# A change to a kernel

A Trainium2 kernel in raw Bass. Each change is traced through the code before it is run; then its result is given, and at the end why.

## The inputs

From the reference program:

~~~python
kernel_name = 'mk_adaln_d2_jaxref_r8_0e26ff'
~~~

The reference program's inputs, by name, type and shape:

~~~text
L0_attn_x: float32 [4, 1024, 128]
L0_attn_W_in: float32 [128, 512]
L0_attn_b_in: float32 [512]
L0_attn_conv_w: float32 [256, 1, 4]
L0_attn_conv_b: float32 [256]
L0_attn_A: float32 [256, 16]
L0_attn_C: float32 [256, 16]
L0_attn_Dp: float32 [256]
L0_attn_W_out: float32 [256, 128]
L0_attn_b_out: float32 [128]
L0_ffn_w_ln1: float32 [128]
L0_ffn_Wq: float32 [128, 1024]
L0_ffn_Wkva: float32 [128, 48]
L0_ffn_Wkvb: float32 [16, 512]
L0_ffn_Wo: float32 [1024, 128]
L0_ffn_w_ln2: float32 [128]
L0_ffn_Wgate: float32 [128, 8]
L0_ffn_expert_bias: float32 [8]
L0_ffn_Wg: float32 [8, 128, 64]
L0_ffn_Wu: float32 [8, 128, 64]
L0_ffn_Wd: float32 [8, 64, 128]
L0_ffn_sWg: float32 [1, 128, 64]
L0_ffn_sWu: float32 [1, 128, 64]
L0_ffn_sWd: float32 [1, 64, 128]
L0_c: float32 [4, 128]
L0_wmod: float32 [128, 768]
L1_attn_Wd_q_w: float32 [128, 64]
L1_attn_Wd_q_b: float32 [64]
L1_attn_Wu_q_w: float32 [64, 128]
L1_attn_Wu_q_b: float32 [128]
L1_attn_Wq_r_w: float32 [64, 128]
L1_attn_Wq_r_b: float32 [128]
L1_attn_Wk_r_w: float32 [128, 128]
L1_attn_Wk_r_b: float32 [128]
L1_attn_Wd_kv_w: float32 [128, 64]
L1_attn_Wd_kv_b: float32 [64]
L1_attn_Wu_k_w: float32 [64, 128]
L1_attn_Wu_k_b: float32 [128]
L1_attn_Wu_v_w: float32 [64, 128]
L1_attn_Wu_v_b: float32 [128]
L1_attn_Wo_w: float32 [128, 128]
L1_attn_Wo_b: float32 [128]
L1_ffn_Wr: float32 [128, 8]
L1_ffn_W1: float32 [8, 128, 512]
L1_ffn_b1: float32 [8, 512]
L1_ffn_W2: float32 [8, 512, 128]
L1_ffn_b2: float32 [8, 128]
L1_ffn_fw1: float32 [128, 512]
L1_ffn_fb1: float32 [512]
L1_ffn_fw2: float32 [512, 128]
L1_ffn_fb2: float32 [128]
L1_c: float32 [4, 128]
L1_wmod: float32 [128, 768]
~~~

## The kernel

This version passes the check below. Parts that the changes do not touch are left out, as marked.

~~~python
import numpy as np
from contextlib import ExitStack, contextmanager
import concourse.bass as bass
from concourse import mybir
F32 = mybir.dt.float32
BF16 = mybir.dt.bfloat16
ALU = mybir.AluOpType
ACT = mybir.ActivationFunctionType
AX = mybir.AxisListType
B, T, D = 4, 1024, 128
N = B * T
E = 256
# ... lines 13 to 15 left out
NG = H // HG
CH = 512
# ... lines 18 to 20 left out
for _name, _n in (("b_in", 4), ("conv_w", 8), ("conv_b", 2), ("Dp", 2), ("b_out", 1), ("ln1", 1), ("ln2", 1),
# ... lines 22 to 25 left out
class State:
    def vec(self, name, k=0):
        return self.vecs[:, VEC[name][0] + k:VEC[name][0] + k + 1]
def batch(b, c=None):
    return slice(b * T, (b + 1) * T) if c is None else slice(b * T + c * CH, b * T + (c + 1) * CH)
@contextmanager
def stage(nc):
    with ExitStack() as ctx:
        ctx.sems = []
        yield ctx
    if ctx.sems:
        with nc.Block() as block:
            @block.gpsimd
            def _(pool):
                nc.clear_and_free_semaphores(ctx.sems)
def semaphore(nc, ctx, name):
    ctx.sems.append(nc.alloc_semaphore(name))
    return ctx.sems[-1]
def setup(nc, S, A):
    with stage(nc) as ctx:
        cT = ctx.enter_context(nc.sbuf_tensor("cT", [D, 2, B], F32))
        cs = ctx.enter_context(nc.sbuf_tensor("cs", [D, 2, B], F32))
        wm = ctx.enter_context(nc.sbuf_tensor("wm", [D, 2, 6 * D], F32))
# ... lines 49 to 55 stand in the diff
        block = ctx.enter_context(nc.Block())
        @block.sync
        def _(sp):
            sp.dma_start(cT[:, 0, :], A["c0T"]).then_inc(loaded, 16)
            sp.dma_start(cT[:, 1, :], A["c1T"]).then_inc(loaded, 16)
            sp.dma_start(wm[:, 0, :], A["wmod0"]).then_inc(loaded, 16)
            sp.dma_start(wm[:, 1, :], A["wmod1"]).then_inc(loaded, 16)
            sp.dma_start(S.vecs[:, :], A["vecs"]).then_inc(loaded, 16)
            sp.dma_start(S.ident[:, :], A["ident"]).then_inc(loaded, 16)
            sp.dma_start(S.mean_sel[:, :, :], A["mean_sel"].rearrange("p (h q) -> p h q", h=2)).then_inc(loaded, 16)
# ... lines 66 to 72 stand in the diff
            act.activation(cs[:, :, :], cT[:, :, :], ACT.Silu).then_inc(silu_done, 1)
        @block.tensor
        def _(pe):
            pe.wait_ge(silu_done, 1)
            for l in range(2):
                for j in range(6):
                    last = pe.matmul(ps[:, l, j, :], wm[:, l, j * D:(j + 1) * D], cs[:, l, :], start=True, stop=True)
            last.then_inc(mod_ready, 1)
        @block.vector
        def _(dve):
            n = 0
            def link(ins):
                nonlocal n
                n += 1
                ins.then_inc(chain, 1)
# ... lines 88 to 90 left out
            dve.tensor_copy(S.ident_bf[:, :], S.ident[:, :])
            dve.wait_ge(mod_ready, 1)
            link(dve.tensor_copy(S.mod[:, :, :, :], ps[:, :, :, :]))
            for l in range(2):
                for j in (1, 4):
                    link(dve.tensor_scalar_add(S.mod[:, l, j, :], S.mod[:, l, j, :], 1.0))
                for j in (2, 5):
                    g = S.mod[:, l, j, :]
# ... lines 99 to 103 left out
def mean_rows(pe, S, ps, sq, b, c):
    h, q = b // 2, 2 * (b % 2) + c
    return pe.matmul(ps[32 * q:32 * q + 32, 0:CH], S.mean_sel[:, h, :], sq[:, batch(b, c)], start=(h == 0), stop=(h == 1))
# ... lines 107 to 109 left out
def layernorm(nc, S, l, kind):
    shift, scale = 3 * kind, 3 * kind + 1
    with stage(nc) as ctx:
# ... lines 113 to 115 left out
        ps = ctx.enter_context(nc.psum_tensor(f"ps_ln{l}{kind}", [D, N], F32))
        sems = [semaphore(nc, ctx, f"ln{l}{kind}_{x}") for x in
                ("mean", "centered", "squared", "variance", "deviation", "inverted", "spread", "scaled", "shifted")]
        mean, centered, squared, variance, deviation, inverted, spread, scaled, shifted = sems
        block = ctx.enter_context(nc.Block())
        @block.tensor
        def _(pe):
            for b in range(B):
                for c in range(2):
                    last = pe.matmul(ps[:, batch(b, c)], S.mean[:, :], S.xT[:, batch(b, c)], start=True, stop=True)
                last.then_inc(mean, 1)
            for b in range(B):
                pe.wait_ge(squared, b + 1)
                mean_rows(pe, S, ps, sq, b, 0).then_inc(variance, 1)
                mean_rows(pe, S, ps, sq, b, 1).then_inc(variance, 1)
            pe.wait_ge(inverted, 1)
            for h in range(2):
                for q in range(4):
                    last = spread_row(pe, S, ps, rows, h, q)
                last.then_inc(spread, 2)
        @block.scalar
        def _(act):
            for b in range(B):
                act.wait_ge(centered, b + 1)
                act.activation(sq[:, batch(b)], xc[:, batch(b)], ACT.Square).then_inc(squared, 1)
            act.wait_ge(variance, 2 * B)
            act.activation(rows[:, :], ps[:, 0:CH], ACT.Sqrt, bias=S.eps[:, 0:1]).then_inc(deviation, 1)
            for b in range(B):
                act.wait_ge(scaled, b + 1)
                act.activation(S.hT[:, batch(b)], S.hT[:, batch(b)], ACT.Identity,
                               bias=S.mod[:, l, shift, b:b + 1]).then_inc(shifted, 1)
        @block.vector
        def _(dve):
            for b in range(B):
                dve.wait_ge(mean, b + 1)
                dve.tensor_tensor(xc[:, batch(b)], S.xT[:, batch(b)], ps[:, batch(b)], ALU.subtract).then_inc(centered, 1)
            dve.wait_ge(deviation, 1)
            dve.reciprocal(rows[:, :], rows[:, :]).then_inc(inverted, 1)
            for b in range(B):
                dve.wait_ge(spread, b + 1)
                dve.scalar_tensor_tensor(out=S.hT[:, batch(b)], in0=xc[:, batch(b)], scalar=S.mod[:, l, scale, b:b + 1],
                                         in1=ps[:, batch(b)], op0=ALU.mult, op1=ALU.mult).then_inc(scaled, 1)
def rmsnorm(nc, S, src, dst, weight, name):
    with stage(nc) as ctx:
        sq = ctx.enter_context(nc.sbuf_tensor(f"sq_{name}", [D, N], F32))
        rows = ctx.enter_context(nc.sbuf_tensor(f"rows_{name}", [D, CH], F32))
        ps = ctx.enter_context(nc.psum_tensor(f"ps_{name}", [D, N], F32))
        squared, meansq, root, inverted, spread = [semaphore(nc, ctx, f"{name}_{x}") for x in
                                           ("squared", "meansq", "root", "inverted", "spread")]
        block = ctx.enter_context(nc.Block())
        @block.scalar
        def _(act):
            for b in range(B):
                act.activation(sq[:, batch(b)], src[:, batch(b)], ACT.Square).then_inc(squared, 1)
            act.wait_ge(meansq, 2 * B)
            act.activation(rows[:, :], ps[:, 0:CH], ACT.Sqrt, bias=S.eps[:, 0:1]).then_inc(root, 1)
        @block.tensor
        def _(pe):
            for b in range(B):
                pe.wait_ge(squared, b + 1)
                mean_rows(pe, S, ps, sq, b, 0).then_inc(meansq, 1)
                mean_rows(pe, S, ps, sq, b, 1).then_inc(meansq, 1)
            pe.wait_ge(inverted, 1)
            for h in range(2):
                for q in range(4):
                    last = spread_row(pe, S, ps, rows, h, q)
                last.then_inc(spread, 2)
        @block.vector
        def _(dve):
            dve.wait_ge(root, 1)
            dve.reciprocal(rows[:, :], rows[:, :]).then_inc(inverted, 1)
            for b in range(B):
                dve.wait_ge(spread, b + 1)
                dve.scalar_tensor_tensor(out=dst[:, batch(b)], in0=src[:, batch(b)], scalar=S.vec(weight),
                                         in1=ps[:, batch(b)], op0=ALU.mult, op1=ALU.mult)
def recurrent(nc, S, A):
    PAD = 3
    with ExitStack() as outer:
        xconv = outer.enter_context(nc.sbuf_tensor("xconv", [128, 2, N], F32))
        sz = outer.enter_context(nc.sbuf_tensor("sz", [128, 2, N], F32))
        A_sb = outer.enter_context(nc.sbuf_tensor("A_sb", [128, 2, 32], F32))
        CT_sb = outer.enter_context(nc.sbuf_tensor("CT_sb", [128, E], F32))
# ... lines 198 to 216 stand in the diff
                    sp.dma_start(CT_sb[32 * b:32 * b + NS, :], A["CT"]).then_inc(loaded, 16)
                sp.dma_start(Wout_sb[:, :, :], A["W_out"].rearrange("(m p) n -> p m n", p=128)).then_inc(loaded, 16)
                load_latent_weights(sp, S, A)
                sp.wait_ge(loaded, 16 * 6)
            @block.gpsimd
            def _(pool):
                pool.memset(A_sb[:, :, :], 0.0)
                pool.memset(xp[:, :, :, 0:PAD], 0.0)
                pool.memset(CT_sb[:, :], 0.0)
# ... lines 226 to 252 stand in the diff
                for b in range(B):
                    dve.wait_ge(evacuated, 4 * b + 2)
                    for k in range(PAD, -1, -1):
                        for m in range(2):
                            x, w, acc = xp[:, m, b, k:k + T], S.vec("conv_w", 4 * m + k), xconv[:, m, batch(b)]
# ... lines 258 to 383 stand in the diff
    W = S.latent = State()
    W.Wq, W.Wk, W.Wl, W.Wvo = sb("Wq", [D, H, 64]), sb("Wk", [D, 128]), sb("Wl", [D, 16]), sb("Wvo", [128, NG, D])
    W.cos, W.sin, W.one_row, W.mask = sb("cos", [128, T]), sb("sin", [128, T]), sb("one_row", [128, 1]), sb("mask", [128, CH])
    W.WqnT, W.WkvbD, W.Wo = sb("WqnT", [128, NG, D]), sb("WkvbD", [128, NG, D]), sb("Wo", [128, NG, D])
    W.loaded = semaphore(nc, ctx, "l_weights_loaded")
    W.count = 10
def load_latent_weights(sp, S, A):
    W = S.latent
    for to, x in ((W.WqnT, "Wq_nT"), (W.Wo, "Wo0")):
        sp.dma_start(to[:, :, :], A[x].rearrange("(g p) d -> p g d", p=128)).then_inc(W.loaded, 16)
    sp.dma_start(W.WkvbD[:, :, :], A["WkvbD"].rearrange("p (g d) -> p g d", g=NG)).then_inc(W.loaded, 16)
    for to, x in ((W.Wk, "WkA"), (W.Wl, "Wkv_l"), (W.cos, "cosP"), (W.sin, "sinP"), (W.one_row, "one_row"), (W.mask, "mask_wide")):
        sp.dma_start(to[:, :], A[x]).then_inc(W.loaded, 16)
    sp.dma_start(W.Wq[:, :, 32:64], A["Wq_r"].rearrange("d (h r) -> d h r", r=32)).then_inc(W.loaded, 16)
def latent_attention(nc, S, A):
    with stage(nc) as ctx:
        xn = ctx.enter_context(nc.sbuf_tensor("xn0", [D, N], F32))
        rmsnorm(nc, S, S.hT, xn, "ln1", "rms1")
        latent_scores(nc, S, A, xn)
def latent_scores(nc, S, A, xn):
    R, M, KT, NGR = 16, 17, T // 128, B * NG
    NQ, NOB, NB, PR, LEAD, NFIRST = 3, 6, 3, 4, 8, 6
    STEPS = [(c, kt, max(c * CH, kt * 128), (c + 1) * CH - max(c * CH, kt * 128)) for c in range(2) for kt in range(4 * c + 4)]
    NI = len(STEPS)
    FIRST = sum(s[0] == 0 for s in STEPS)
    DIAGONAL = [i for i, (c, kt, q0, _) in enumerate(STEPS) if q0 == kt * 128]
# ... lines 410 to 468 left out
    with stage(nc) as ctx:
        def sb(name, shape, dt=F32):
            return ctx.enter_context(nc.sbuf_tensor("l_" + name, shape, dt))
        def sem(name):
            return semaphore(nc, ctx, "l_" + name)
        W = S.latent
        Wq, Wk, Wl, Wvo, cos, sin, one_row, mask = W.Wq, W.Wk, W.Wl, W.Wvo, W.cos, W.sin, W.one_row, W.mask
        Q = [sb(f"Q{i}", [128, 2, T]) for i in range(NQ)]
        Qh = [sb(f"Qh{i}", [128, 2, T], BF16) for i in range(2)]
        Ql = [sb(f"Ql{i}", [128, 2, T], BF16) for i in range(2)]
        K = [sb(f"K{i}", [128, T]) for i in range(2)]
# ... lines 480 to 492 left out
        ps_t = ctx.enter_context(nc.psum_tensor("l_ps_t", [128, NB, CH], F32))
        ps_o = ctx.enter_context(nc.psum_tensor("l_ps_o", [128, CH], F32))
# ... lines 495 to 504 left out
        block = ctx.enter_context(nc.Block())
# ... lines 506 to 540 left out
        def _(pe):
            def tile(k):
                return ps_t[:, k % NB, :]
            def emit(u):
# ... lines 545 to 577 left out
                else:
                    _, n, p, c = unit
                    h = (n % NG) * HG + 2 * p
                    pe.matmul(tile(t), Wq[:, h:h + 2, :].rearrange("d h r -> d (h r)"),
                              xn[:, batch(n // NG, c)], start=True, stop=True).then_inc(tile_ready, 1)
# ... lines 583 to 649 left out
        def _(act):
            act.wait_ge(absorbed, 1)
            act.activation(Wq[:, :, 0:32], ps_st[0][:, 0, :].rearrange("d (h r) -> d h r", r=32), ACT.Identity).then_inc(absorb_kept, 1)
            act.activation(Wvo[:, :, :].rearrange("p g d -> p (g d)"), ps_st[0][:, 1, :], ACT.Identity).then_inc(absorb_kept, 1)
            def turned(n):
# ... lines 655 to 657 left out
                act.activation(m_row[n % 2][:, :], ps_st[turn_item(n) % 2][0:4 * KT, 0, 0:128], ACT.Identity).then_inc(consumed, 1)
            def keep(n, c):
# ... lines 660 to 662 left out
                act.activation(o[n % NOB][:, c * CH:(c + 1) * CH], ps_o[:, :], ACT.Identity).then_inc(o_kept, 1)
            def halve(u):
# ... lines 665 to 668 left out
                if units[u][0] == "k":
                    act.activation(Kh[x % 2][:, cols], K[x % 2][:, cols], ACT.Identity).then_inc(halved, 1)
                else:
                    act.activation(Qh[x % 2][:, units[u][2], cols], Q[x % NQ][:, units[u][2], cols], ACT.Identity).then_inc(halved, 1)
# ... lines 673 to 693 left out
        def _(pool):
            for b in range(B):
                pool.memset(V[b][:, :, 0:1], 1.0).then_inc(ones_set, 1)
            def rotate(u):
# ... lines 698 to 707 left out
                pool.tensor_tensor(place(u)[0], t1[r % 2][:, :], t2[r % 2][:, :], ALU.add).then_inc(summed, 1)
# ... lines 709 to 744 left out
        def _(dve):
# ... lines 746 to 750 left out
            def take(u):
# ... lines 752 to 754 left out
                if kind == "max":
                    _, n, qt, p, lo, w = unit
                    for a in range(2):
                        ps = ps_t[:, (t + a) % NB, 0:w]
                        to = m_half[:, lo // CH, a, p, qt:qt + 1]
# ... lines 760 to 810 left out
def head_weights(nc, ctx, S, A):
    def sb(name, shape):
        return ctx.enter_context(nc.sbuf_tensor("h_" + name, shape, F32))
    W = S.head = State()
    W.Wd, W.bd, W.Wu, W.Wk, W.Wkv = sb("Wd", [D, 2, 64]), sb("bd", [128, 1]), sb("Wu", [64, 3, D]), sb("Wk", [D, 2, D]), sb("Wkv", [128, 2, D])
    W.Wo, W.bv, W.cos, W.sin = sb("Wo", [128, NG, D]), sb("bv", [128, NG]), sb("cos", [128, T]), sb("sin", [128, T])
    W.loaded = semaphore(nc, ctx, "h_weights_loaded")
    W.count = 15
def load_head_weights(sp, S, A):
    W = S.head
    for to, x in ((W.Wd[:, 0, :], "Wd_q"), (W.Wd[:, 1, :], "Wd_kv"), (W.bd[0:64, :], "bd_q"), (W.bd[64:128, :], "bd_kv"),
                  (W.Wu[:, 0, :], "Wq_r1"), (W.Wu[:, 1, :], "Wq_r1s"), (W.Wu[:, 2, :], "Wu_q"), (W.Wk[:, 0, :], "Wk_r1"),
                  (W.Wk[:, 1, :], "Wk_r1s"), (W.Wkv[64:128, 0, :], "Wu_k"), (W.Wkv[64:128, 1, :], "Wu_v"), (W.bv[:, :], "bvG"),
                  (W.cos[:, :], "cos1"), (W.sin[:, :], "sin1")):
        sp.dma_start(to, A[x]).then_inc(W.loaded, 16)
    sp.dma_start(W.Wo[:, :, :], A["WoG1"].rearrange("p (g d) -> p g d", g=NG)).then_inc(W.loaded, 16)
def head_attention(nc, S, A):
# ... lines 828 to 832 left out
    NB, PR, NBUF, NOB, NLOAD, MIX = 3, 4, 4, 7, 12, 16
# ... lines 834 to 853 left out
    q1 = nc.dram_tensor("q1_parts", [B, 3, 128, T], BF16).ap()
    k1 = nc.dram_tensor("k1_parts", [B, 3, 128, T], BF16).ap()
    with stage(nc) as ctx:
        def sb(name, shape, dt=F32):
            return ctx.enter_context(nc.sbuf_tensor("h_" + name, shape, dt))
        def sem(name):
            return semaphore(nc, ctx, "h_" + name)
        W = S.head
# ... lines 862 to 865 left out
        Q = [sb(f"Q{i}", [128, 2, T], BF16) for i in range(NBUF)]
        K = [sb(f"K{i}", [128, 2, T], BF16) for i in range(NBUF)]
# ... lines 868 to 879 left out
        ps_o = ctx.enter_context(nc.psum_tensor("h_ps_o", [128, CH], F32))
# ... lines 881 to 888 left out
        block = ctx.enter_context(nc.Block())
# ... lines 890 to 909 left out
        def load_part(eng, n, u):
            src, to = (q1, k1)[u][n // NG], (Q, K)[u][n % NBUF]
# ... lines 912 to 970 left out
        def _(pe):
# ... lines 972 to 975 left out
            def product(key):
                kind, b, x = key[0], key[1], item[key]
                to = free_slot(x)[:, :, :].rearrange("p a c -> p (a c)")
# ... lines 979 to 1012 left out
            def turn(n):
                to = free_slot(item["turn", n])
# ... lines 1015 to 1017 left out
            def scores(n, i, p):
                c, kt = i // KT, i % KT
                to = free_slot(item["s", n, i, p])
# ... lines 1021 to 1065 left out
        def _(act):
            def evict(key):
# ... lines 1068 to 1079 left out
                else:
# ... lines 1081 to 1084 left out
                    to = {"a": a_, "b": b_, "u": u_}[kind[1]]["qk".index(kind[0])]
                    bias = {"qa": "Wq_r_b", "qb": "Wq_r_bs", "qu": "Wu_q_b", "ka": "Wk_r_b", "kb": "Wk_r_bs", "ku": "Wu_k_b"}[kind]
# ... lines 1087 to 1196 left out
NT = N // 128
X = 8
def route(nc, S, A, src, comb):
    name = "r0_"
    with stage(nc) as ctx:
        def sb(n, shape, dt=F32):
            return ctx.enter_context(nc.sbuf_tensor(name + n, shape, dt))
        def sem(n):
            return semaphore(nc, ctx, name + n)
        Wg, bias, number = sb("W", [D, X]), sb("bias", [128, X]), sb("number", [128, X])
# ... lines 1207 to 1212 left out
        ps = ctx.enter_context(nc.psum_tensor(name + "ps", [128, NT, X], F32))
        ps_t = ctx.enter_context(nc.psum_tensor(name + "ps_t", [3 * X, 2, T // 2], F32))
        loaded, made, chain, diff, exped, weighed, turned, kept = [
            sem(x) for x in ("loaded", "made", "chain", "diff", "exped", "weighed", "turned", "kept")]
        block = ctx.enter_context(nc.Block())
        NLOAD = 3
        @block.sync
        def _(sp):
            sp.dma_start(Wg[:, :], A["Wgate"]).then_inc(loaded, 16)
            sp.dma_start(number[:, :], A["number"].partition_broadcast(128)).then_inc(loaded, 16)
            sp.dma_start(bias[:, :], A["gate_b"].partition_broadcast(128)).then_inc(loaded, 16)
            load_gated_weights(sp, S, A)
        @block.gpsimd
        def _(pool):
            pool.memset(S.gated.Wg[:, X // 2, 64:128], 0.0).then_inc(S.gated.padded, 1)
            pool.memset(S.gated.Wu[:, X // 2, 64:128], 0.0).then_inc(S.gated.padded, 1)
            pool.wait_ge(S.gated.padded, 2)
            pool.memset(S.gated.Wd[64:128, X // 2, :], 0.0).then_inc(S.gated.padded, 1)
        @block.tensor
        def _(pe):
            pe.wait_ge(loaded, 16 * NLOAD)
            for t in range(NT):
                last = pe.matmul(ps[:, t, :], src[:, t:N:NT], Wg[:, :], start=True, stop=True)
            last.then_inc(made, 1)
            pe.wait_ge(weighed, 1)
            for q in range(B):
                if q >= 2:
                    pe.wait_ge(kept, q - 1)
                for t in range(8):
                    last = pe.transpose(ps_t[:, q % 2, t * 64:(t + 1) * 64].bitcast(BF16), parts[:, q * 8 + t, :, :].rearrange("p n x -> p (n x)"), S.ident_bf[:, :])
                last.then_inc(turned, 1)
        @block.scalar
        def _(act):
            act.wait_ge(diff, 1)
            act.activation(e2[:, :], e2[:, :], ACT.Exp).then_inc(exped, 1)
            for q in range(B):
                act.wait_ge(turned, q + 1)
                to = comb[:, :].rearrange("r (p t) -> r t p", t=NT)[:, q * 8:(q + 1) * 8, :]
                act.activation(to, ps_t[:, q % 2, :].bitcast(BF16).rearrange("r (t p) -> r t p", p=128), ACT.Identity).then_inc(kept, 1)
# ... lines 1252 to 1289 left out
def gated_weights(nc, ctx, S):
# ... lines 1291 to 1293 left out
    W = S.gated = State()
    W.Wg, W.Wu, W.Wd = sb("Wg", [D, NP, 128]), sb("Wu", [D, NP, 128]), sb("Wd", [128, NP, D])
    W.pick = sb("pick", [3 * X, NP - 1, 128])
    W.loaded, W.padded = semaphore(nc, ctx, "g_loaded"), semaphore(nc, ctx, "g_padded")
def load_gated_weights(sp, S, A):
    W, NP = S.gated, X // 2 + 1
    for to, x in ((W.Wg, "Wg"), (W.Wu, "Wu")):
        sp.dma_start(to[:, 0:NP - 1, :].rearrange("p n (a i) -> p (n a) i", a=2), A[x].rearrange("e d i -> d e i")).then_inc(W.loaded, 16)
    sp.dma_start(W.Wd[:, 0:NP - 1, :], A["Wd"].rearrange("(n a) i d -> (a i) n d", a=2)).then_inc(W.loaded, 16)
    for to, x in ((W.Wg[:, NP - 1, 0:64], "sWg"), (W.Wu[:, NP - 1, 0:64], "sWu"), (W.Wd[0:64, NP - 1, :], "sWd")):
        sp.dma_start(to, A[x][0]).then_inc(W.loaded, 16)
    sp.dma_start(W.pick[:, :, :], A["pick_e"].rearrange("e (n p) -> e n p", p=128)).then_inc(W.loaded, 16)
def gated_experts(nc, S, A, xn, comb):
    NC = N // CH
    NP = X // 2 + 1
    W = S.gated
    with stage(nc) as ctx:
        def sb(name, shape, dt=F32):
            return ctx.enter_context(nc.sbuf_tensor("g_" + name, shape, dt))
        def sem(name):
            return semaphore(nc, ctx, "g_" + name)
# ... lines 1315 to 1318 left out
        ps_g, ps_u, ps_w, ps_o = psum("ps_g"), psum("ps_u"), psum("ps_w"), psum("ps_o")
        cast, up_done, gated, multiplied, made, summed, kept, joined = [
            sem(x) for x in ("cast", "up", "gated", "multiplied", "made", "summed", "kept", "joined")]
        block = ctx.enter_context(nc.Block())
        @block.gpsimd
        def _(pool):
            pool.wait_ge(W.loaded, 16 * 7)
            pool.tensor_copy(pick[:, :, :], W.pick[:, :, :]).then_inc(cast, 1)
        @block.sync
        def _(sp):
            load_head_weights(sp, S, A)
# ... lines 1330 to 1359 left out
        def _(act):
            for x in range(NC * NP):
                act.wait_ge(up_done, x + 1)
                if x >= 2:
                    act.wait_ge(made, x - 1)
                act.activation(act_g[x % 2][:, :], ps_g[x % 2][:, :], ACT.Silu).then_inc(gated, 1)
# ... lines 1366 to 1390 left out
    S.y_rows = nc.dram_tensor("y_rows", [2 * N + X * CAP, D], F32).ap()
    S.zero = ctx.enter_context(nc.sbuf_tensor("zero", [128, T], F32))
    S.rows_cleared, S.zero_set = semaphore(nc, ctx, "rows_cleared"), semaphore(nc, ctx, "zero_set")
    S.rows_count = 2 * N // T
# ... lines 1395 to 1398 left out
def capacity_experts(nc, S, A):
# ... lines 1400 to 1411 left out
    with stage(nc) as ctx:
# ... lines 1413 to 1416 left out
        def sem(name):
            return semaphore(nc, ctx, "c_" + name)
# ... lines 1419 to 1447 left out
        ps_y, ps_t = [psum(f"ps_y{i}") for i in range(2)], [psum(f"ps_t{i}") for i in range(2)]
        loaded, fb_loaded, experts_loaded, set_, rows_turned, rows_kept, rows_stored = [
            sem(x) for x in ("loaded", "fb_loaded", "experts_loaded", "set", "rows_turned", "rows_kept", "rows_stored")]
# ... lines 1451 to 1456 left out
        block = ctx.enter_context(nc.Block())
        @block.sync
        def _(sp):
# ... lines 1460 to 1479 left out
            for c in range(NC):
                sp.wait_ge(joined, c + 1)
                sp.dma_start(A["out"][:, c * CH:(c + 1) * CH], S.xT[:, c * CH:(c + 1) * CH]).then_inc(stored, 16)
# ... lines 1483 to 1617 left out
        def _(act):
            def keep_rows(q):
                act.wait_ge(rows_turned, q + 1)
                act.activation(rows[:, q * CH:(q + 1) * CH], ps_t[q % 2][:, :], ACT.Identity).then_inc(rows_kept, 1)
            def bend(k):
# ... lines 1623 to 1626 left out
                for half in range(2):
                    act.wait_ge(up_done, 2 * k + half + 1)
                    for f in range(2):
                        i = 2 * half + f
                        bias = S.vec("fb1", i) if kind == "fb" else S.vec("b1", 4 * x + i)
                        act.activation(hidden[k % 2][:, i, 0:n], ps_h[half][:, f, 0:n], ACT.Gelu, bias=bias).then_inc(gelu, 1)
            def keep_fb(c):
# ... lines 1634 to 1637 left out
                act.activation(y_fb[c % NEARLY][:, :], ps_y[k % 2][:, :], ACT.Identity, bias=fbg[:, b:b + 1], scale=S.mod[:, 1, 5, b:b + 1]).then_inc(fb_kept, 1)
# ... lines 1639 to 1653 left out
        def _(pool):
            pool.memset(ones[:, :], 1.0).then_inc(set_, 1)
            pool.wait_ge(rows_stored, 16 * (NT // 4))
            pool.wait_ge(from_made, 1)
            for e in range(X):
                for j in TILES[e]:
                    pool.indirect_dma_start(out=G[:, j, :], out_offset=None, in_=x_rows[:, :],
                                            in_offset=bass.IndirectOffsetOnAxis(ap=from_row[:, j:j + 1], axis=0)).then_inc(gathered[e], 16)
            pool.wait_ge(S.rows_cleared, 16 * S.rows_count)
            pool.wait_ge(to_made, 1)
            for j in range(ST):
                pool.wait_ge(y_made, 1 + max(i for i, (t, _, _) in enumerate(sum(PIECES, [])) if t == j))
                pool.indirect_dma_start(out=S.y_rows[:, :], out_offset=bass.IndirectOffsetOnAxis(ap=to_row[:, j:j + 1], axis=0),
                                        in_=Y[:, j, :], in_offset=None).then_inc(scattered, 16)
        @block.vector
        def _(dve):
            n = 0
            def link(ins):
                nonlocal n
                n += 1
                ins.then_inc(chain, 1)
# ... lines 1675 to 1680 left out
            dve.tensor_scalar(fbg[:, :], S.mod[:, 1, 5, :], S.vec("fb2"), None, ALU.mult).then_inc(bias_made, 1)
# ... lines 1682 to 1697 left out
            dve.tensor_tensor(e2[:, :], top[1][:, :], top[0][:, :], ALU.subtract).then_inc(diff, 1)
            link(dve.tensor_tensor(work[:, :, :], hot[0][:, :, :], hot[1][:, :, :], ALU.add))
            dve.wait_ge(set_, 1)
            for e in range(X):
                link(dve.tensor_tensor(elig[:, e, :], work[:, :, e], notfb[:, :], ALU.mult))
                dve.tensor_tensor_scan(count[:, e, :], ones[:, :], elig[:, e, :], start, ALU.mult, ALU.add).then_inc(elig_ready, 1)
# ... lines 1704 to 1707 left out
            dve.tensor_scalar(fbm[:, :], notfb[:, :], -1.0, 1.0, ALU.mult, ALU.add).then_inc(mask_made, 1)
# ... lines 1709 to 1740 left out
            link(dve.scalar_tensor_tensor(out=d[:, :], in0=inv[:, 0, :], scalar=float(NT), in1=inv[:, 1, :], op0=ALU.mult, op1=ALU.add))
            link(dve.tensor_scalar(big[:, :], d[:, :], float(N), float(N), ALU.is_gt, ALU.mult))
            link(dve.tensor_tensor(g[:, :], d[:, :], big[:, :], ALU.subtract))
            dve.tensor_scalar(from_row[:, :], g[:, :], -1.0, 0.0, ALU.add, ALU.max).then_inc(from_made, 1)
            link(dve.scalar_tensor_tensor(out=z[:, :], in0=d[:, :], scalar=0.0, in1=spill, op0=ALU.is_equal, op1=ALU.mult))
            dve.scalar_tensor_tensor(out=to_row[:, :], in0=d[:, :], scalar=-1.0, in1=z[:, :], op0=ALU.add, op1=ALU.add).then_inc(to_made, 1)
            link(dve.tensor_tensor(wslot[:, :], inv[:, 2, :], inv[:, 3, :], ALU.add))
            link(dve.tensor_tensor(wslot[:, :], wslot[:, :], inv[:, 4, :], ALU.add))
# ... lines 1749 to 1755 left out
            def weigh(e):
# ... lines 1757 to 1759 left out
                for i, (j, lo, hi) in enumerate(PIECES[e]):
                    if made >= 4:
                        dve.wait_ge(y_made, made - 3)
                    dve.tensor_tensor_reduce(out=Y[lo:hi, j, :], in0=ps_y[k % 2][lo:hi, i * D:(i + 1) * D], in1=b2[lo:hi, e, :], scale=wslot[lo:hi, j:j + 1],
                                             scalar=0.0, op0=ALU.add, op1=ALU.add, accum_out=junk[made % 4][lo:hi, :]).then_inc(y_made, 1)
                    made += 1
            def add_fb(c):
# ... lines 1767 to 1771 left out
                dve.tensor_tensor(S.xT[:, c * CH:(c + 1) * CH], S.xT[:, c * CH:(c + 1) * CH], masked[:, :], ALU.add).then_inc(fb_added, 1)
# ... lines 1773 to 1784 left out
            for c in range(NC):
# ... lines 1786 to 1788 left out
                dve.scalar_tensor_tensor(out=S.xT[:, cols], in0=ps_t[c % 2][:, :], scalar=S.mod[:, 1, 5, c // 2:c // 2 + 1], in1=S.xT[:, cols],
                                         op0=ALU.mult, op1=ALU.add).then_inc(joined, 1)
def program(nc, A):
    S = State()
    with ExitStack() as ctx:
        S.xT = ctx.enter_context(nc.sbuf_tensor("xT_sb", [D, N], F32))
        S.hT = ctx.enter_context(nc.sbuf_tensor("hT", [D, N], F32))
        S.vecs = ctx.enter_context(nc.sbuf_tensor("vecs_sb", [D, NVEC], F32))
        S.mod = ctx.enter_context(nc.sbuf_tensor("mod", [D, 2, 6, B], F32))
        S.mean = ctx.enter_context(nc.sbuf_tensor("mean_mat", [D, D], F32))
        S.mean_sel = ctx.enter_context(nc.sbuf_tensor("mean_sel_sb", [D, 2, 32], F32))
        S.spread = ctx.enter_context(nc.sbuf_tensor("spread_sb", [D, 2, D], F32))
        S.ident = ctx.enter_context(nc.sbuf_tensor("ident_sb", [D, D], F32))
        S.ident_bf = ctx.enter_context(nc.sbuf_tensor("ident_bf", [D, D], BF16))
        S.eps = ctx.enter_context(nc.sbuf_tensor("eps", [D, 1], F32))
        with nc.Block() as block:
            @block.gpsimd
            def _(pool):
# ... lines 1807 to 1812 stand in the diff
            layernorm(nc, S, 0, 1)
            latent_attention(nc, S, A)
        with stage(nc) as late:
            row_scratch(nc, late, S)
            with stage(nc) as middle:
                head_weights(nc, middle, S, A)
                with stage(nc) as half:
                    gated_weights(nc, half, S)
                    xn = half.enter_context(nc.sbuf_tensor("xn_moe", [D, N], F32))
                    comb = half.enter_context(nc.sbuf_tensor("comb0", [3 * X, N], BF16))
                    rmsnorm(nc, S, S.hT, xn, "ln2", "rms2")
# ... lines 1824 to 1829 left out
def layout(i):
# ... lines 1831 to 1840 left out
    v = {
        "b_in": cols(i["L0_attn_b_in"]),
        "conv_w": i["L0_attn_conv_w"].reshape(2, 128, 4).transpose(1, 0, 2).reshape(128, 8),
        "conv_b": cols(i["L0_attn_conv_b"]), "Dp": cols(i["L0_attn_Dp"]), "b_out": cols(i["L0_attn_b_out"]),
# ... lines 1845 to 1851 left out
    a = {
        "xT": i["L0_attn_x"].reshape(N, D).T, "c0T": i["L0_c"].T, "c1T": i["L1_c"].T,
        "wmod0": i["L0_wmod"], "wmod1": i["L1_wmod"],
        "vecs": np.concatenate([v[n] for n in VEC], axis=1),
        "W_in": i["L0_attn_W_in"], "A": i["L0_attn_A"], "CT": i["L0_attn_C"].T, "W_out": i["L0_attn_W_out"],
# ... lines 1857 to 1907 left out
    arrays, A = {}, {}
    for name, a in layout(inputs).items():
        arrays["in_" + name] = a
        A[name] = nc.dram_tensor("in_" + name, a.shape, mybir.dt.from_np(a.dtype), kind="ExternalInput").ap()
# ... lines 1912 to 1915 left out
~~~

## The check

Each version is built for the chip and then run in the instruction-level simulator with its race detector on. The run must end, and the outputs must be finite and agree with the reference within bounds. A version can fail by a data race, a semaphore race, a deadlock, NaN or inf, wrong values, a read of memory that it has not written, or a refusal by the build. The simulator fills memory that was never written with NaN and refuses most reads of bytes that still belong to an earlier tile.

## Change 1, to the kernel above

~~~diff
--- before.py
+++ after.py
@@ -49,7 +49,7 @@
         sign = ctx.enter_context(nc.sbuf_tensor("sign", [D, B], F32))
         mag = ctx.enter_context(nc.sbuf_tensor("mag", [D, B], F32))
         ps = ctx.enter_context(nc.psum_tensor("ps_mod", [D, 2, 6, B], F32))
-        loaded = semaphore(nc, ctx, "loaded")
+        loaded, in_loaded = semaphore(nc, ctx, "loaded"), semaphore(nc, ctx, "in_loaded")
         silu_done = semaphore(nc, ctx, "silu_done")
         mod_ready = semaphore(nc, ctx, "mod_ready")
         chain = semaphore(nc, ctx, "setup_chain")
@@ -66,7 +66,9 @@
             sp.dma_start(S.spread[:, :, :], A["spread"].rearrange("p (h q) -> p h q", h=2)).then_inc(loaded, 16)
             for b in range(B):
                 sp.dma_start(S.xT[:, batch(b)], A["xT"][:, batch(b)]).then_inc(loaded, 16)
+            sp.dma_start(S.W_in[:, :], A["W_in"]).then_inc(in_loaded, 16)
             sp.wait_ge(loaded, 192)
+            sp.wait_ge(in_loaded, 16)
         @block.scalar
         def _(act):
             act.wait_ge(loaded, 192)
@@ -198,19 +200,23 @@
         Wout_sb = outer.enter_context(nc.sbuf_tensor("Wout_sb", [128, 2, D], F32))
         hs = outer.enter_context(nc.sbuf_tensor("hs", [128, 1 + T], F32))
         with stage(nc) as ctx:
-            W_in = ctx.enter_context(nc.sbuf_tensor("W_in", [D, 4 * 128], F32))
+            ROUNDS, TOLERANCE, STEPS = 6, 1e-5, 64
             xp = ctx.enter_context(nc.sbuf_tensor("xp", [128, 2, B, PAD + T], F32))
-            ps = ctx.enter_context(nc.psum_tensor("ps_in", [128, 2, 2, T], F32))
-            loaded = semaphore(nc, ctx, "ssm_loaded")
-            in_loaded = semaphore(nc, ctx, "ssm_in_loaded")
-            padded = semaphore(nc, ctx, "ssm_padded")
-            projected = semaphore(nc, ctx, "ssm_projected")
-            evacuated = semaphore(nc, ctx, "ssm_evacuated")
-            tapped = semaphore(nc, ctx, "ssm_tapped")
+            v, f, r, slope, d = [ctx.enter_context(nc.sbuf_tensor("newton_" + x, [128, T], F32)) for x in ("v", "f", "r", "slope", "d")]
+            worst = ctx.enter_context(nc.sbuf_tensor("worst", [128, 2], F32))
+            failed = ctx.enter_context(nc.sbuf_tensor("failed", [1, 1], mybir.dt.int32))
+            ps = [ctx.enter_context(nc.psum_tensor(f"ps_in{i}", [128, T], F32)) for i in range(3)]
+            u = ctx.enter_context(nc.psum_tensor("u", [128, T], F32))
+            loaded, padded, projected, evacuated, tapped, convolved, driven, stepped = [
+                semaphore(nc, ctx, "ssm_" + x) for x in
+                ("loaded", "padded", "projected", "evacuated", "tapped", "convolved", "driven", "stepped")]
+            started, added, tanh_done, squared, residual, sloped, scanned, corrected = [
+                semaphore(nc, ctx, "newton_" + x) for x in
+                ("started", "added", "tanh", "squared", "residual", "sloped", "scanned", "corrected")]
+            judged, worst_turned = semaphore(nc, ctx, "newton_judged"), semaphore(nc, ctx, "newton_turned")
             block = ctx.enter_context(nc.Block())
             @block.sync
             def _(sp):
-                sp.dma_start(W_in[:, :], A["W_in"]).then_inc(in_loaded, 16)
                 sp.wait_ge(padded, 1)
                 sp.dma_start(A_sb[:, :, 0:NS], A["A"].rearrange("(m p) n -> p m n", p=128)).then_inc(loaded, 16)
                 for b in range(B):
@@ -226,27 +232,56 @@
                 pool.drain().then_inc(padded, 1)
             @block.tensor
             def _(pe):
-                pe.wait_ge(in_loaded, 16)
-                for r in range(2 * B):
-                    b, kind = r // 2, r % 2
-                    if r >= 2:
-                        pe.wait_ge(evacuated, 2 * (r - 1))
-                    for m in range(2):
-                        w = W_in[:, (2 * kind + m) * 128:(2 * kind + m + 1) * 128]
-                        for c in range(2):
-                            last = pe.matmul(ps[:, r % 2, m, c * CH:(c + 1) * CH], w, S.hT[:, batch(b, c)],
-                                             start=True, stop=True)
+                def drive(b):
+                    pe.wait_ge(convolved, 2 * (b + 1))
+                    for c in range(2):
+                        for m in range(2):
+                            last = pe.matmul(u[32 * b:32 * b + 32, c * CH:(c + 1) * CH], A_sb[:, m, :],
+                                             xconv[:, m, batch(b, c)], start=(m == 0), stop=(m == 1))
+                    last.then_inc(driven, 1)
+                for x in range(4 * B):
+                    b, kind, m = x // 4, x // 2 % 2, x % 2
+                    if x >= 3:
+                        pe.wait_ge(evacuated, x - 2)
+                    for c in range(2):
+                        last = pe.matmul(ps[x % 3][:, c * CH:(c + 1) * CH], S.W_in[:, (2 * kind + m) * 128:(2 * kind + m + 1) * 128],
+                                         S.hT[:, batch(b, c)], start=True, stop=True)
                     last.then_inc(projected, 1)
+                    if x == 0:
+                        pe.wait_ge(loaded, 16 * 6)
+                    if x % 4 == 3 and b:
+                        drive(b - 1)
+                drive(B - 1)
+                pe.wait_ge(judged, 2)
+                pe.transpose(ps[0][0:1, 0:128], worst[:, 0:1], S.ident[:, :]).then_inc(worst_turned, 1)
             @block.scalar
             def _(act):
                 act.wait_ge(padded, 1)
-                for r in range(2 * B):
-                    b, kind = r // 2, r % 2
-                    act.wait_ge(projected, r + 1)
-                    for m in range(2):
-                        to = sz[:, m, batch(b)] if kind else xp[:, m, b, PAD:PAD + T]
-                        act.activation(to, ps[:, r % 2, m, :], ACT.Sigmoid if kind else ACT.Identity,
-                                       bias=S.vec("b_in", 2 * kind + m)).then_inc(evacuated, 1)
+                for x in range(4 * B):
+                    b, kind, m = x // 4, x // 2 % 2, x % 2
+                    act.wait_ge(projected, x + 1)
+                    to = sz[:, m, batch(b)] if kind else xp[:, m, b, PAD:PAD + T]
+                    act.activation(to, ps[x % 3][:, :], ACT.Sigmoid if kind else ACT.Identity,
+                                   bias=S.vec("b_in", 2 * kind + m)).then_inc(evacuated, 1)
+                for i in range(ROUNDS):
+                    if i == 0:
+                        act.wait_ge(driven, B)
+                        act.activation(f[:, :], u[:, :], ACT.Tanh).then_inc(tanh_done, 1)
+                    else:
+                        act.wait_ge(added, i)
+                        act.activation(f[:, :], v[:, :], ACT.Tanh).then_inc(tanh_done, 1)
+                    act.wait_ge(tanh_done, i + 1)
+                    act.activation(slope[:, :], f[:, :], ACT.Square).then_inc(squared, 1)
+                act.wait_ge(judged, 4)
+                act.wait_ge(corrected, ROUNDS)
+                with act.If(act.value_load(failed[0:1, 0:1], min_val=0, max_val=1) > 0):
+                    act.sem_inc(stepped, 1)
+                    with act.Fori(0, T // STEPS) as i:
+                        for j in range(STEPS):
+                            act.wait_ge(stepped, i * STEPS + (j + 1))
+                            act.activation(hs[:, bass.ds(i * STEPS + (j + 1), 1)], u[:, bass.ds(i * STEPS + j, 1)], ACT.Tanh,
+                                           bias=hs[:, bass.ds(i * STEPS + j, 1)]).then_inc(stepped, 1)
+                act.drain()
             @block.vector
             def _(dve):
                 n = 0
@@ -258,126 +293,116 @@
                             if k == PAD:
                                 ins = dve.tensor_scalar(acc, x, w, S.vec("conv_b", m), ALU.mult, ALU.add)
                             else:
-                                dve.wait_ge(tapped, n - 1)
+                                dve.wait_ge(tapped, n if k == 0 and m else n - 1)
                                 ins = dve.scalar_tensor_tensor(out=acc, in0=x, scalar=w, in1=acc, op0=ALU.mult, op1=ALU.add)
-                            ins.then_inc(tapped, 1)
-                            n += 1
-        with stage(nc) as ctx:
-            ROUNDS, TOLERANCE, STEPS = 8, 1e-5, 64
-            f, r, slope, d = [ctx.enter_context(nc.sbuf_tensor("newton_" + x, [128, T], F32)) for x in ("f", "r", "slope", "d")]
-            worst = ctx.enter_context(nc.sbuf_tensor("worst", [128, 2], F32))
-            failed = ctx.enter_context(nc.sbuf_tensor("failed", [1, 1], mybir.dt.int32))
-            u = ctx.enter_context(nc.psum_tensor("u", [128, T], F32))
-            worst_row = ctx.enter_context(nc.psum_tensor("worst_row", [1, 128], F32))
-            driven, stepped = semaphore(nc, ctx, "ssm_driven"), semaphore(nc, ctx, "ssm_stepped")
-            added, tanh_done, squared, residual, sloped, scanned, corrected = [
-                semaphore(nc, ctx, "newton_" + x) for x in ("added", "tanh", "squared", "residual", "sloped", "scanned", "corrected")]
-            judged, worst_turned = semaphore(nc, ctx, "newton_judged"), semaphore(nc, ctx, "newton_turned")
-            block = ctx.enter_context(nc.Block())
-            @block.tensor
-            def _(pe):
-                for c in range(2):
-                    for b in range(B):
-                        for m in range(2):
-                            last = pe.matmul(u[32 * b:32 * b + 32, c * CH:(c + 1) * CH], A_sb[:, m, :],
-                                             xconv[:, m, batch(b, c)], start=(m == 0), stop=(m == 1))
-                last.then_inc(driven, 1)
-                pe.wait_ge(judged, 2)
-                pe.transpose(worst_row[:, :], worst[:, 0:1], S.ident[:, :]).then_inc(worst_turned, 1)
-            @block.vector
-            def _(dve):
-                dve.memset(hs[:, :], 0.0).then_inc(corrected, 1)
-                dve.wait_ge(driven, 1)
-                with dve.Fori(0, ROUNDS) as i:
-                    dve.wait_ge(corrected, i + 1)
-                    dve.tensor_tensor(f[:, :], u[:, :], hs[:, 0:T], ALU.add).then_inc(added, 1)
+                            if k:
+                                ins.then_inc(tapped, 1)
+                                n += 1
+                            else:
+                                ins.then_inc(convolved, 1)
+                dve.memset(hs[:, 0:1], 0.0).then_inc(started, 1)
+                for i in range(ROUNDS):
+                    fresh = i in (1, ROUNDS - 1)
+                    if i >= 2 and not fresh:
+                        dve.tensor_tensor(v[:, 1:T], v[:, 1:T], d[:, 0:T - 1], ALU.add).then_inc(added, 1)
+                    if i >= 2:
+                        dve.tensor_tensor(hs[:, 1:1 + T], hs[:, 1:1 + T], d[:, :], ALU.add).then_inc(corrected, 1)
+                    if fresh:
+                        dve.wait_ge(started, 1)
+                        dve.wait_ge(corrected, i)
+                        dve.tensor_tensor(v[:, :], u[:, :], hs[:, 0:T], ALU.add).then_inc(added, 1)
                     dve.wait_ge(tanh_done, i + 1)
-                    dve.tensor_tensor(r[:, :], f[:, :], hs[:, 1:1 + T], ALU.subtract).then_inc(residual, 1)
+                    if i:
+                        dve.wait_ge(corrected, i)
+                        dve.tensor_tensor(r[:, :], f[:, :], hs[:, 1:1 + T], ALU.subtract).then_inc(residual, 1)
                     dve.wait_ge(squared, i + 1)
                     dve.tensor_scalar(slope[:, :], slope[:, :], -1.0, 1.0, ALU.mult, ALU.add).then_inc(sloped, 1)
-                    dve.wait_ge(residual, i + 1)
                     dve.wait_ge(sloped, i + 1)
-                    dve.tensor_tensor_scan(d[:, :], slope[:, :], r[:, :], 0.0, ALU.mult, ALU.add).then_inc(scanned, 1)
-                    dve.wait_ge(scanned, i + 1)
-                    dve.tensor_tensor(hs[:, 1:1 + T], hs[:, 1:1 + T], d[:, :], ALU.add).then_inc(corrected, 1)
-                dve.wait_ge(corrected, ROUNDS + 1)
-                dve.tensor_tensor(d[:, :], r[:, :], r[:, :], ALU.mult).then_inc(judged, 1)
+                    if i == 0:
+                        dve.tensor_tensor_scan(hs[:, 1:1 + T], slope[:, :], f[:, :], 0.0, ALU.mult, ALU.add).then_inc(corrected, 1)
+                    else:
+                        dve.wait_ge(residual, i)
+                        dve.tensor_tensor_scan(d[:, :], slope[:, :], r[:, :], 0.0, ALU.mult, ALU.add).then_inc(scanned, 1)
+                        dve.wait_ge(scanned, i)
+                dve.tensor_tensor(hs[:, 1:1 + T], hs[:, 1:1 + T], d[:, :], ALU.add).then_inc(corrected, 1)
+                dve.tensor_tensor(slope[:, :], r[:, :], r[:, :], ALU.mult).then_inc(judged, 1)
                 dve.wait_ge(judged, 1)
-                dve.tensor_reduce(worst[:, 0:1], d[:, :], AX.X, ALU.max).then_inc(judged, 1)
+                dve.tensor_reduce(worst[:, 0:1], slope[:, :], AX.X, ALU.max).then_inc(judged, 1)
                 dve.wait_ge(worst_turned, 1)
-                dve.tensor_reduce(worst[0:1, 1:2], worst_row[:, :], AX.X, ALU.max).then_inc(judged, 1)
+                dve.tensor_reduce(worst[0:1, 1:2], ps[0][0:1, 0:128], AX.X, ALU.max).then_inc(judged, 1)
                 dve.wait_ge(judged, 3)
                 dve.tensor_scalar(failed[:, :], worst[0:1, 1:2], TOLERANCE ** 2, None, ALU.is_gt).then_inc(judged, 1)
-            @block.scalar
-            def _(act):
-                with act.Fori(0, ROUNDS) as i:
-                    act.wait_ge(added, i + 1)
-                    act.activation(f[:, :], f[:, :], ACT.Tanh).then_inc(tanh_done, 1)
-                    act.wait_ge(tanh_done, i + 1)
-                    act.activation(slope[:, :], f[:, :], ACT.Square).then_inc(squared, 1)
-                act.wait_ge(judged, 4)
-                act.wait_ge(corrected, ROUNDS + 1)
-                with act.If(act.value_load(failed[0:1, 0:1], min_val=0, max_val=1) > 0):
-                    act.sem_inc(stepped, 1)
-                    with act.Fori(0, T // STEPS) as i:
-                        for j in range(STEPS):
-                            act.wait_ge(stepped, i * STEPS + (j + 1))
-                            act.activation(hs[:, bass.ds(i * STEPS + (j + 1), 1)], u[:, bass.ds(i * STEPS + j, 1)], ACT.Tanh,
-                                           bias=hs[:, bass.ds(i * STEPS + j, 1)]).then_inc(stepped, 1)
-                act.drain()
         with stage(nc) as ctx:
-            ps_y = ctx.enter_context(nc.psum_tensor("ps_y", [128, 2, T], F32))
-            ps_o = ctx.enter_context(nc.psum_tensor("ps_o", [128, 2, T], F32))
+            ps_y = [ctx.enter_context(nc.psum_tensor(f"ps_y{i}", [128, T], F32)) for i in range(2)]
+            ps_o = [ctx.enter_context(nc.psum_tensor(f"ps_o{i}", [128, T], F32)) for i in range(2)]
             o = ctx.enter_context(nc.sbuf_tensor("o_ssm", [128, 2, T], F32))
             read, skipped, gated, out_ready, biased, added = [
                 semaphore(nc, ctx, f"ssm_{x}") for x in ("read", "skipped", "gated", "out", "biased", "added")]
             block = ctx.enter_context(nc.Block())
+            PAIRS = B // 2
             @block.tensor
             def _(pe):
-                for b in range(B + 1):
-                    if b < B:
-                        if b:
-                            pe.wait_ge(skipped, 2 * b)
+                def outputs(pair, m):
+                    x = 2 * pair + m
+                    for c in range(2):
+                        for a in range(2):
+                            b = 2 * pair + a
+                            if x and c == 0:
+                                pe.wait_ge(skipped, 2 * (x - 1) + a + 1)
+                            pe.matmul(ps_y[a][:, c * CH:(c + 1) * CH], CT_sb[32 * b:32 * b + 32, m * 128:(m + 1) * 128],
+                                      hs[32 * b:32 * b + 32, 1 + c * CH:1 + (c + 1) * CH], start=True, stop=True).then_inc(read, 1)
+                def project(b):
+                    pe.wait_ge(gated, 2 * (b + 1))
+                    if b >= 2:
+                        pe.wait_ge(biased, b - 1)
+                    for c in range(2):
                         for m in range(2):
-                            for c in range(2):
-                                last = pe.matmul(ps_y[:, m, c * CH:(c + 1) * CH],
-                                                 CT_sb[32 * b:32 * b + 32, m * 128:(m + 1) * 128],
-                                                 hs[32 * b:32 * b + 32, 1 + c * CH:1 + (c + 1) * CH], start=True, stop=True)
-                            last.then_inc(read, 1)
-                    if b >= 1:
-                        p = b - 1
-                        pe.wait_ge(gated, 2 * b)
-                        if p >= 2:
-                            pe.wait_ge(biased, p - 1)
-                        for c in range(2):
-                            for m in range(2):
-                                last = pe.matmul(ps_o[:, p % 2, c * CH:(c + 1) * CH], Wout_sb[:, m, :],
-                                                 xconv[:, m, batch(p, c)], start=(m == 0), stop=(m == 1))
-                        last.then_inc(out_ready, 1)
+                            last = pe.matmul(ps_o[b % 2][:, c * CH:(c + 1) * CH], Wout_sb[:, m, :],
+                                             xconv[:, m, batch(b, c)], start=(m == 0), stop=(m == 1))
+                    last.then_inc(out_ready, 1)
+                for pair in range(PAIRS):
+                    outputs(pair, 0)
+                    if pair:
+                        project(2 * pair - 2)
+                        project(2 * pair - 1)
+                    outputs(pair, 1)
+                project(B - 2)
+                project(B - 1)
             @block.scalar
             def _(act):
                 for b in range(B):
                     act.wait_ge(out_ready, b + 1)
                     if b >= 2:
                         act.wait_ge(added, b - 1)
-                    act.activation(o[:, b % 2, :], ps_o[:, b % 2, :], ACT.Identity, bias=S.vec("b_out")).then_inc(biased, 1)
+                    act.activation(o[:, b % 2, :], ps_o[b % 2][:, :], ACT.Identity, bias=S.vec("b_out")).then_inc(biased, 1)
             @block.vector
             def _(dve):
-                for b in range(B + 1):
-                    if b < B:
+                def add(b):
+                    dve.wait_ge(biased, b + 1)
+                    dve.scalar_tensor_tensor(out=S.xT[:, batch(b)], in0=o[:, b % 2, :], scalar=S.mod[:, 0, 2, b:b + 1],
+                                             in1=S.xT[:, batch(b)], op0=ALU.mult, op1=ALU.add).then_inc(added, 1)
+                def skip(pair, m):
+                    for a in range(2):
+                        b = 2 * pair + a
+                        dve.wait_ge(read, 4 * (2 * pair + m) + 3 + a)
+                        dve.scalar_tensor_tensor(out=xconv[:, m, batch(b)], in0=xconv[:, m, batch(b)], scalar=S.vec("Dp", m),
+                                                 in1=ps_y[a][:, :], op0=ALU.mult, op1=ALU.add).then_inc(skipped, 1)
+                def gate(pair):
+                    for a in range(2):
+                        b = 2 * pair + a
                         for m in range(2):
-                            dve.wait_ge(read, 2 * b + m + 1)
-                            dve.scalar_tensor_tensor(out=xconv[:, m, batch(b)], in0=xconv[:, m, batch(b)], scalar=S.vec("Dp", m),
-                                                     in1=ps_y[:, m, :], op0=ALU.mult, op1=ALU.add).then_inc(skipped, 1)
-                        for m in range(2):
-                            dve.wait_ge(skipped, 2 * b + m + 1)
+                            dve.wait_ge(skipped, 4 * pair + 2 * m + a + 1)
                             dve.tensor_tensor(xconv[:, m, batch(b)], xconv[:, m, batch(b)], sz[:, m, batch(b)],
                                               ALU.mult).then_inc(gated, 1)
-                    if b >= 1:
-                        p = b - 1
-                        dve.wait_ge(biased, b)
-                        dve.scalar_tensor_tensor(out=S.xT[:, batch(p)], in0=o[:, p % 2, :], scalar=S.mod[:, 0, 2, p:p + 1],
-                                                 in1=S.xT[:, batch(p)], op0=ALU.mult, op1=ALU.add).then_inc(added, 1)
+                for pair in range(PAIRS):
+                    skip(pair, 0)
+                    skip(pair, 1)
+                    gate(pair)
+                    if pair:
+                        add(2 * pair - 2)
+                        add(2 * pair - 1)
+                add(B - 2)
+                add(B - 1)
 def latent_weights(nc, ctx, S, A):
     def sb(name, shape):
         return ctx.enter_context(nc.sbuf_tensor("l_" + name, shape, F32))
@@ -1807,6 +1832,7 @@
                 pool.memset(S.eps[:, :], LN_EPS)
         with stage(nc) as early:
             latent_weights(nc, early, S, A)
+            S.W_in = early.enter_context(nc.sbuf_tensor("W_in", [D, 4 * 128], F32))
             setup(nc, S, A)
             layernorm(nc, S, 0, 0)
             recurrent(nc, S, A)
~~~

### Trace

1. Hunks in order.
 - `setup`: new semaphore `in_loaded` and a DMA into `S.W_in`; SP waits on it.
 - `recurrent`, allocation: the two stages become one. `W_in` leaves; `v, f, r, slope, d` join `xp`. PSUM is three `ps_in` plus `u`. Semaphores are regrouped.
 - PE: per-tile projections, `drive(b)`, and a transpose into `ps[0]`.
 - ACT: per-tile evacuation, unrolled Newton, the fallback.
 - DVE: `tapped`/`convolved`, Newton with incremental `v`, the judging.
 - Output stage: pairs of batches, `ps_y[a]`, `ps_o[b % 2]`, rewritten counts.
 - `program`: `S.W_in` allocated in `early`.

2. `S.W_in`: who writes it before PE reads it? `early.enter_context(...)` precedes `setup`, whose SP queue does `.then_inc(in_loaded, 16)` and `sp.wait_ge(in_loaded, 16)`. The block ends after that wait, and PE reads in a later block. `loaded` stays at 192, since the new DMA counts elsewhere. Written in time.

3. Space. Each [128, T] F32 PSUM tensor is 4 KiB, two banks; 3 + 1 tensors take 8 banks. The output stage has 2 + 2 such tensors, again 8. SBUF in the merged stage: xT 16, hT 16, xconv 32, sz 32, xp 32.1, Newton 20, hs 4, plus a few KiB and the latent weights, well under the roughly 208 KiB in the Trainium skill's SBUF page. `W_in` adds 2 KiB during latent attention, whose total cannot be formed because allocations there are left out.

4. Projection slots. x=0,1,2 use `ps[0..2]`. x=3 waits `evacuated` 1, the eviction of x=0. x=9 waits 7, eviction of x=6. x=15 waits 13, eviction of x=12. ACT evacuates in x order. DVE's `wait_ge(evacuated, 4 * b + 2)` is still right: x=4b and 4b+1 are the two `xp` halves. ACT waits `padded` before any of them, so the pad columns are ordered before DVE too.

5. Convolution counts. Does leaving k=0 out of `tapped` break the waits? Batch b starts with n=6b. k=3 gives 6b+1, 6b+2. k=2 waits 6b+1, then 6b+2. k=1 waits 6b+3, then 6b+4. k=0, m=0 sees n=6b+6 and waits 6b+5, which is k=1, m=0. k=0, m=1 sees the same n and, by `n if k == 0 and m`, waits 6b+6, which is k=1, m=1. Each accumulation waits for its own predecessor, for b=0 and b=3 alike.

6. `drive(b)` waits `convolved` 2(b+1), both final taps. `A_sb` is covered by `pe.wait_ge(loaded, 16 * 6)` at x=0; the six DMAs are A, four CT, W_out, and SP issues them only after `padded`. Could PE block itself? At x=7, drive(0) needs convolved 2, needing only evacuated 2 from x=0,1. At x=15, drive(2) needs evacuated 10. The last drive needs evacuated 14, and PE has already issued x=15. No cycle. Output quadrants are 32b; the m=0/m=1 groups in one bank run in sequence, so no open group is cleared.

7. Newton, first trip. ACT waits `driven` 4, tanh of `u` into f, tanh_done 1; waits it; square into slope. DVE waits tanh_done 1, squared 1, makes slope, waits sloped 1, and scans directly into `hs[:, 1:1 + T]`, corrected 1. The old start was hs=0, so r equalled f and hs became d; this is the same arithmetic. Column 0 comes from the memset with `started`.

8. Trip i=1. DVE waits started 1 and corrected 1, writes v from u and hs, added 1. Is u settled? DVE passed tanh_done 1, which ACT posts after `driven` 4 and after its own read of u. ACT overwrites f and slope only after added 1, which follows the finished scan. r waits tanh_done 2 and corrected 1; residual 1, sloped 2, scanned 1 are each waited.

9. Trip i=2. `v[:, 1:T]` takes `d[:, 0:T - 1]`: v[t] = u[t] + hs[t], and hs[t] changes by d[t-1], so the shift is right. The write of v follows tanh_done 2 (ACT finished reading it) and scanned 1. hs += d gives corrected 2, waited before r. The next scan overwrites d; its readers are closed by corrected 2 and by added 2 through tanh_done 3.

10. Trip i=5. corrected has been 1 (i=0), 2, 3, 4 (i=2..4) and becomes 5; the fresh branch waits 5 and writes v, added 5, which ACT awaits. residual and scanned reach 5. After the loop corrected becomes 6, equal to ROUNDS, which ACT awaits. `slope` receives r*r after scanned 5, so its last reader is done.

11. Judging. `pe.transpose(ps[0][0:1, 0:128], ...)` reuses a bank that ACT evacuated at x=15. PE waits judged 2; DVE reached that after tanh_done 6, which ACT posts after that eviction. The Trainium skill gives ScalarE a strict FIFO queue and VectorE a legal PSUM read. The transpose is fp32 to PSUM. DVE's reduce waits worst_turned 1. Closed, with no bank conflict.

12. Do six rounds suffice, against eight? If the squared residual in the last round exceeds TOLERANCE squared, the ACT branch recomputes hs column by column from u, after judged 4 and corrected 6. So fewer rounds cost time, not accuracy, provided the fallback runs as written; its waits count 1 to T against one increment per step.

13. Output stage, x=2*pair+m. PE's `read` order is c0a0, c0a1, c1a0, c1a1. DVE waits 4x+3+a: 3 and 4 at x=0, 15 and 16 at x=3, exactly the c=1 matmul of its a. `skipped` numbers are 2x+a+1; PE at x waits 2(x-1)+a+1, the reader of the same `ps_y[a]`. The two row tiles write different banks, meeting the tensor page's neighbour rule in the Trainium skill's PSUM page on row tiles sharing a bank. Matmuls complete in program order, so the counts are sound.

14. Gate waits 4*pair+2*m+a+1, the matching skip. `gated` numbers 4*pair+2a+m+1 give project(b) its 2(b+1). `ps_o[b % 2]` reuse at b=2 waits biased 1; o reuse waits added 1. Cycle check: PE order is outputs(0,0), (0,1), (1,0), project 0, 1, outputs(1,1), project 2, 3. DVE's skip(1,1) needs read 16, PE's outputs(1,1) needs skipped 5 and 6 and project 1 needs gated 4, both earlier on DVE. add(0) follows gate(1) while ACT holds b=2 for added 1; PE does not need it for project 2's biased 1, which is ACT's b=0. Everything drains.

15. Weighing. No fault was met. The riskiest new access is the transpose into `ps[0]`, closed by `pe.wait_ge(judged, 2)` through DVE's tanh_done waits. Residual doubt lies in the 2 KiB held during latent attention and in the fallback. The forecast is a pass.

Verdict before the run: it passes the check (chance of passing: 85 in 100).

### Result

The version passed the check. It also gave the right result on a Trainium2 chip.

## Why change 1 passed

A near version failed with a data race:

~~~text
RaceCondition: Single-core race (core 0)
READ(xconv) without proper synchronization with prior op WRITE(xconv) which is DVE instruction #42, but this READ is only synchronized with DVE instructions through #41.
[cut]
~~~

From that version to this one:

~~~diff
--- before.py
+++ after.py
@@ -294,5 +294,5 @@
                                 ins = dve.tensor_scalar(acc, x, w, S.vec("conv_b", m), ALU.mult, ALU.add)
                             else:
-                                dve.wait_ge(tapped, n - 1)
+                                dve.wait_ge(tapped, n if k == 0 and m else n - 1)
                                 ins = dve.scalar_tensor_tensor(out=acc, in0=x, scalar=w, in1=acc, op0=ALU.mult, op1=ALU.add)
                             if k:
~~~

The change lets only taps with `if k:` raise `tapped`; the k=0 taps raise `convolved` instead. So n stands still at 6b+6 for both k=0 taps of batch b. With `n - 1`, both would wait for 6b+5, which is the k=1, m=0 tap. That serves k=0, m=0. But k=0, m=1 reads the `acc` that k=1, m=1 wrote, whose increment is 6b+6.

`dve.wait_ge(tapped, n if k == 0 and m else n - 1)` raises that one wait to 6b+6; batch 0 waits for 6, the last batch for 24.

The near version differs in this wait alone. Its message names a READ of `xconv`, covered through DVE #41 while the WRITE is DVE #42: one increment short. The reader is not named; likely it is the k=0, m=1 tap. In the kernel before the change every tap incremented `tapped`, so `n - 1` always named the tap two back, which is the same half's previous tap.

The deciding rule is that a same-engine read after write on VectorE needs a wait that covers the writer, or an explicit drain: the message enforces it, and the Trainium skill's VectorE page says the DRAIN after every op does not make such a read safe. This version passed in the simulator and on the chip; the near version's race on a chip is not run.

The trace in hindsight. The forecast was right. Step 5 decided it: it counted n=6b+6 at both final taps and matched the wait of 6b+6 to k=1, m=1, exactly what the near version lacked. Step 3 leaves the latent attention total open because its allocations are left out; the passing build settles that space question. Step 12 assumes the fallback runs as written; whether the fallback was taken is not shown, so the pass settles the output but not that branch. Step 15 calls the `ps[0]` transpose the riskiest access, though the near version broke at the tap wait of step 5.

To carry over. When some instructions of an accumulation chain move their increments to another semaphore, recount each remaining same-engine wait against its own predecessor, above all where the software counter stops advancing.
